# A change to a kernel

A Trainium2 kernel in raw Bass. Each change is traced through the code before it is run; then its result is given, and at the end why.

## The inputs

From the reference program:

~~~python
kernel_name = 'mk_metaformer_d4_conv_nhwc128_r4_5825f9'
~~~

The reference program's inputs, by name, type and shape:

~~~text
x: float32 [32, 16, 16, 32]
L0_conv_w_qkv: float32 [32, 384]
L0_conv_w_out: float32 [128, 32]
L0_conv_b_out: float32 [32]
L0_conv_ln_scale: float32 [32]
L0_ffn_sigma: float32 [16]
L0_ffn_phi: float32 [1024, 16]
L0_ffn_M_u: float32 [4, 3, 32, 32]
L0_ffn_M_phi_plus: float32 [4, 16, 32, 32]
L0_ffn_M_phi_minus: float32 [4, 16, 32, 32]
L0_ffn_log_weights: float32 [4]
L0_ffn_gumbel: float32 [4]
L1_conv_Wa1: float32 [32, 16]
L1_conv_ba1: float32 [16]
L1_conv_Wa2: float32 [32, 16]
L1_conv_ba2: float32 [16]
L1_conv_Wb1: float32 [32, 16]
L1_conv_bb1: float32 [16]
L1_conv_Wb2: float32 [32, 16]
L1_conv_bb2: float32 [16]
L1_conv_ln2_g: float32 [16]
L1_conv_ln2_b: float32 [16]
L1_conv_Wg: float32 [32, 32]
L1_conv_bg: float32 [32]
L1_conv_Wz: float32 [16, 32]
L1_conv_bz: float32 [32]
L1_ffn_W: float32 [32, 32]
L1_ffn_V: float32 [32, 32]
L1_ffn_gamma: float32 [32]
L1_ffn_beta: float32 [32]
L2_conv_W: float32 [9, 32, 32]
L2_ffn_gate_w: float32 [16, 32]
L2_ffn_gate_b: float32 [16]
L2_ffn_weight1: float32 [16, 33, 128]
L2_ffn_weight2: float32 [16, 129, 32]
L3_conv_W: float32 [9, 32, 32]
L3_ffn_W: float32 [32, 32]
L3_ffn_V: float32 [32, 32]
L3_ffn_gamma: float32 [32]
L3_ffn_beta: float32 [32]
~~~

## The kernel

This version passes the check below. Parts that the changes do not touch are left out, as marked.

~~~python
import math
from contextlib import ExitStack
import numpy as np
import concourse.bass as bass
from concourse import mybir
F32 = mybir.dt.float32
I32 = mybir.dt.int32
ALU = mybir.AluOpType
ACT = mybir.ActivationFunctionType
AX = mybir.AxisListType.X
P = 128
B, H, W, C = 32, 16, 16, 32
T = H * W
NQ = P // C
G = B // NQ
NT = T // NQ
CH = 4
BANK = G * T // CH
# ... lines 19 to 21 left out
HEADS, DH = 4, 32
# ... lines 23 to 49 left out
FILTER_ROWS = [(at + to, rows) for at in (0, 64)
               for to, rows in ((0, slice(0, KF)), (KF, slice(64, 64 + AR)), (KF + AR, slice(KF + AR, 64)))]
SPEC_ROWS = [(at + to, rows) for at in (0, 64)
             for to, rows in ((0, slice(0, KF)), (KF, slice(64, 64 + AR)), (32, slice(32, 32 + KF)))]
# ... lines 54 to 60 left out
CONSTS = [("centre", P), ("mean32", P), ("ident", P), ("quarter", P), ("ones", 1), ("par16", 8)]
# ... lines 62 to 82 left out
def build(nc, force_steps=False, **d):
    x, out = d["x"], d["out"]
    with ExitStack() as ctx:
# ... lines 86 to 92 left out
        xn = sb("xn", [P, G * T])
        xnQ = xn[:, :].rearrange("p (g t) -> p g t", g=G)
        xnH = xR[:, :, :].rearrange("p t b -> p (t b)").rearrange("p (h g w) -> p h g w", h=H, g=G)
        sq = sb("sq", [P, 2, BANK])
        lnv = sb("lnv", [P, 2, BANK])
        rs = sb("rs", [P, 2, BANK])
# ... lines 99 to 103 left out
        AT_FFT = AT_TOEP + N_TOEP
        AT_W2 = AT_FFT + N_FFT + N_PHI + T
        arena = sb("arena", [P, AT_W2 + N_W])
        bank = ctx.enter_context(nc.psum_tensor("bank", [P, 8, BANK], F32))
        def pack(name, parts):
            tile = sb("sb_" + name, [P, width(parts)])
            at, cols = 0, {}
            for part, n in parts:
                cols[part] = tile[:, at:at + n]
                at += n
            return tile, cols
# ... lines 115 to 117 left out
        ident, ones, quarter = c_["ident"], c_["ones"], c_["quarter"]
# ... lines 119 to 123 left out
        wvo = sb("wvo", [P, NQ, P])
# ... lines 125 to 137 left out
        c_, at_ = {}, AT_FFT
        for part, n_ in W_FFT:
            c_[part] = arena[:, at_:at_ + n_]
            at_ += n_
# ... lines 142 to 144 left out
        phi_f = arena[:, at_:at_ + N_PHI]
        phi_t = arena[:, at_ + N_PHI:at_ + N_PHI + T].rearrange("p (k n) -> p k n", k=2)
# ... lines 147 to 152 left out
        sq_t = attn_scratch[:, 0:2 * BANK].rearrange("p (k n) -> p k n", k=2)
# ... lines 154 to 159 left out
        r_stu = attn_scratch[:, 6144:6144 + BANK]
# ... lines 161 to 176 left out
        def S(name):
            if name not in s:
                s[name] = sem(name)
            return s[name]
# ... lines 181 to 186 left out
        def flat(a, j):
            return a[:, j * BANK:(j + 1) * BANK]
# ... lines 189 to 231 left out
        def centre_tok(pe, j):
            for g in (2 * j, 2 * j + 1):
                for h in range(2):
                    at_ = 2 * (g % 2) + h
                    last = pe.matmul(bank[:, j, at_ * P:at_ * P + P], xQ[:, g, HT * h:HT * h + HT], centre,
# ... lines 237 to 244 left out
        def ln_apply_rows(dve, k, j, first_row=None):
            i = ln_at(k) + j
            dve.wait_ge(S("ln_rstd"), i + 1)
            to = flat(xn, j).rearrange("p (n q g) -> p q n g", q=NQ, g=G)
            of, by = (a.rearrange("p (q n g) -> p q n g", q=NQ, g=G) for a in (bank[:, j, :], rs[:, i % 2, :]))
            rest = slice(0, QT)
            if first_row is not None:
                dve.tensor_tensor(first_row.rearrange("p w (q g) -> p q w g", q=NQ), of[:, :, 0:NQ, :], by[:, :, 0:NQ, :],
                                  ALU.mult).then_inc(S("row_done"), 1)
                rest = slice(NQ, QT)
            dve.tensor_tensor(to[:, :, rest, :], of[:, :, rest, :], by[:, :, rest, :], ALU.mult).then_inc(S("ln_applied"), 1)
        def ln_square(act, i):
            act.wait_ge(S("ln_centred"), i + 1)
            if i >= 2:
                act.wait_ge(S("ln_var"), i - 1)
            act.activation(sq[:, i % 2, :], bank[:, centre_bank(i), :], ACT.Square).then_inc(S("ln_squared"), 1)
        def ln_rstd(act, i):
            act.wait_ge(S("ln_var"), i + 1)
            if i >= 2:
                act.wait_ge(S("ln_rstd"), i - 1)
            act.activation(lnv[:, i % 2, :], bank[:, var_bank(i), :], ACT.Ln, bias=LN_EPS[norm_of(i)])\
                .then_inc(S("ln_logged"), 1)
            act.wait_ge(S("ln_logged"), i + 1)
            if i >= 2:
                act.wait_ge(S("ln_applied"), i - 1)
            act.activation(rs[:, i % 2, :], lnv[:, i % 2, :], ACT.Exp, scale=-0.5).then_inc(S("ln_rstd"), 1)
        def ln_act(act, k):
            ln_square(act, ln_at(k))
            for j in range(CH):
                if j + 1 < CH:
                    ln_square(act, ln_at(k) + j + 1)
                ln_rstd(act, ln_at(k) + j)
        def ln_dve(dve, k, apply=None):
            for j in range(CH):
                i = ln_at(k) + j
                dve.wait_ge(S("ln_rstd"), i + 1)
                if apply is None:
                    dve.tensor_tensor(flat(xn, j), bank[:, j, :], rs[:, i % 2, :], ALU.mult)\
                        .then_inc(S("ln_applied"), 1)
                else:
                    apply(j, i)
        at = [0, attn_scratch]
        def cut(n):
            at[0] += n
            assert at[0] <= (9216 if at[1] is attn_scratch else 24000)
            return at[1][:, at[0] - n:at[0]]
        def buf(n, k=2):
# ... lines 292 to 298 stand in the diff
        cwt = cut(2 * NQ * 64).rearrange("p (k g c) -> p k g c", k=2 * NQ, c=C)
        nkm = cut(32)
        kz = cut(32)
        rkz = cut(32)
        qm = cut(32).rearrange("p (k n) -> p k n", k=2)
        qz = cut(32).rearrange("p (k n) -> p k n", k=2)
        qrz = cut(32).rearrange("p (k n) -> p k n", k=2)
        yb = xR[:, :, :].rearrange("p t b -> p (t b)")
        U = CH * NQ
        XM_END = 12288
        at[:] = [0, arena]
        a_bd = cut(64 * 8 * 16).rearrange("p (m g i) -> p m g i", m=64, g=8)
        ab_pre = cut(2048)
        xm = cut(G * T)
        assert at[0] == XM_END
        xmQ = by_batch(xm)
        a_in = cut(1024)
        b_in = cut(1024)
        a_s = cut(1024)
        b_s = cut(2048).rearrange("p (m h) -> p m h", h=2 * W)
        zc = cut(1024)
        gate = cut(2048)
        zq = ab_pre[:, 0:1024]
        zn = ab_pre[:, 1024:2048]
        z_cols = zn
        zT = a_bd.rearrange("p m g i -> p (m g i)")[:, 0:1024]
        upd = a_bd.rearrange("p m g i -> p (m g i)")[:, 2048:4096]
        zst = cut(4 * 64).rearrange("p (k n) -> p k n", k=4)
        at[0] = 0
        y_ = cut(G * RES * (PASS + 1)).rearrange("p (h r n g) -> p h r n g", h=2, r=RES, g=HALF)
        z_ = cut(G * T).rearrange("p (h r n g) -> p h r n g", h=2, r=RES, g=HALF)
        y_old = cut(PASS * G).rearrange("p (h n g) -> p h n g", h=2, g=HALF)
        moved = cut(2)
        yT = cut(2 * G * PASS).rearrange("p (k g c) -> p k g c", k=2, g=G)
        bst = cut(CH * 6).rearrange("p (k n) -> p k n", n=6)
        mv = cut(2)
        rst = cut(16)
        at[0] = XM_END
        carry = cut(H * 6 * B).rearrange("p (h w b) -> p h w b", h=H, w=6)
        at[0] = 0
        ex = cut(1024).rearrange("p (j t) -> p j t", j=4)
# ... lines 340 to 372 left out
        FIRST_OUT, LAST_OUT = slice(LAST_RES + 1, RES), slice(0, LAST_RES + 1)
# ... lines 374 to 385 left out
        def load_x(engine, half, qs):
            gs = slice(G // 2 * half, G // 2 * half + G // 2)
            for q in qs:
                engine.dma_start(xN[C * q:C * q + C, gs, :, :],
                                 x.rearrange("(g q) (h v) w c -> q (h v w) g c", q=NQ, v=1)
                                 [q].rearrange("(r k) g c -> r g k c", k=8)[:, gs]).then_inc(S(f"x_in{half}"), 16)
        @block.sync
        def _(sp):
# ... lines 394 to 400 left out
            load("consts_in", consts[:, 2 * P:], d["consts"][:, 2 * P:])
# ... lines 402 to 425 left out
        def _(pool):
# ... lines 427 to 431 left out
            link(pool.memset(wvo[:, :, :], 0.0))
# ... lines 433 to 441 left out
            def spread_turn(m):
                pool.wait_ge(S("filt_sb"), m + 1)
                for w_ in (1, 0):
                    to = slice(0, 2 * C if w_ else P)
# ... lines 446 to 448 left out
            for u in range(U):
# ... lines 450 to 484 left out
            def experts():
# ... lines 486 to 489 left out
                def diagonal(j):
                    pool.wait_ge(S("moe_sum"), j + 1)
                    link(pool.tensor_scalar(share_d[:, j, :], ident, mo[:, 8 + j:9 + j], None, ALU.mult))
# ... lines 493 to 503 left out
        def _(pe):
            mm = pe.matmul
            def full(ps, lhsT, rhs):
                return mm(ps, lhsT, rhs, start=True, stop=True)
            def keep_busy(n, k, cols=BANK):
                for _ in range(n):
                    full(bank[:, k, 0:cols], ident, consts[:, 0:cols])
            pe.wait_ge(S("zeroed"), WVO_ZERO)
            for _ in range(BUSY_START):
                full(bank[:, 4, :], wvo[:, 0, :], wvo[:, :, :])
# ... lines 514 to 523 left out
            def filters(m):
                if m == 0:
                    pe.wait_ge(S("phi_cols"), 1)
                    pe.wait_ge(S("wm_seg"), 1)
                    pe.wait_ge(S("phi_f"), 1)
                else:
                    pe.wait_ge(S("filt_sb"), m)
                two = [slice(64 * half, 64 * half + 64) for half in range(2)]
                wm = wm_raw.rearrange("p f (d e) -> p f d e", e=C)
                for k in range(4):
                    for half in range(2):
                        full(bank[C * k:C * k + C, 4 + half, 0:2 * FREQ], wm[two[half], 0, :, C // 2 * half + m],
                             phi_f[two[half], 2 * FREQ * k:2 * FREQ * k + 2 * FREQ])
                for k in range(4):
                    for half in range(2):
                        w_e = wm[two[half], max(1, k), :, C // 2 * half + m]
                        if k < 2:
                            full(bank[C * k:C * k + C, 4 + half, 2 * FREQ:4 * FREQ], w_e,
                                 phi_f[two[half], 2 * FREQ * (k + 2):2 * FREQ * (k + 2) + 2 * FREQ])
                        else:
                            last = full(bank[C * k:C * k + C, 4 + half, 2 * FREQ:2 * FREQ + LAGS], w_e,
                                        phi_cols[two[half], 0:LAGS])
                last.then_inc(S("filt_ps"), 1)
            def filter_lags():
                pe.wait_ge(S("phi_cols"), 1)
                for k in range(2):
                    last = pe.transpose(bank[:, 4, k * HT:(k + 1) * HT], phi_cols[:, k * HT:(k + 1) * HT], ident)
                last.then_inc(S("phi_t_ps"), 1)
            def filter_spectra():
                pe.wait_ge(S("w_fft_in"), 16)
                pe.wait_ge(S("phi_t"), 1)
                mm(bank[:, 4, :], phi_t[:, 0, :], f_far, start=True, stop=False)
                mm(bank[:, 4, :], phi_t[:, 1, :], f_near, start=False, stop=True)
                full(bank[:, 5, :], phi_t[:, 0, :], f_near).then_inc(S("phi_f_ps"), 1)
            pe.wait_ge(S("w_attn_in"), 16)
            full(bank[:, 1, 0:P], wv_t, wo_bd).then_inc(S("wvo_ps"), 1)
            def attn_proj(u):
                j, q = divmod(u, NQ)
                pe.wait_ge(S("ln_applied"), j + 1)
                if u >= 1:
                    pe.wait_ge(S("k_exp"), u)
                full(bank[:, 0, :], wk[:, q, :], flat(xn, j)).then_inc(S("k_ps"), 1)
                if u == 0:
                    ln_spread(pe, 2)
# ... lines 568 to 586 stand in the diff
                    pe.wait_ge(S("ln_logged"), CH)
                    pe.wait_ge(S("consts_in"), 16)
                if u >= 1:
                    pe.wait_ge(S("k_rows"), u)
# ... lines 591 to 607 stand in the diff
                pe.wait_ge(S("q_norm"), NQ * (j + 1))
                if j >= 1:
                    pe.wait_ge(S("attn_y"), j)
                for g in range(2):
                    for q in range(NQ):
                        u = NQ * j + q
                        last = full(bank[C * q:C * q + C, 7, g * T:(g + 1) * T], cwt[:, u % (2 * NQ), g, :],
                                    qn[:, u % QN, g * T:(g + 1) * T])
                last.then_inc(S("attn_ps"), 1)
            def centre_y(j):
# ... lines 618 to 623 stand in the diff
                    filter_lags()
                if 0 <= i - 1 < U:
                    attn_mid(i - 1)
# ... lines 627 to 633 stand in the diff
                    pe.wait_ge(S("filt_sb"), C // 2)
                    keep_busy(BUSY_DRAIN, 4)
                if i >= 3 and (i - 3) % NQ == NQ - 1:
                    attn_out((i - 3) // NQ)
                for m in filter_turn(i, 1):
                    filters(m)
                if i == U:
                    centre_y(0)
                if i == U + 1:
                    pe.wait_ge(S("filt_sb"), C // 2)
                    centre_y(1)
                    ln_spread(pe, CH)
            centre_y(2)
            ln_spread(pe, CH + 1)
            centre_y(3)
            ln_spread(pe, CH + 2)
            def token_chunk(j):
                pe.wait_ge(S("x_attn"), j + 1)
                centre_tok(pe, j)
            def transform(g):
                pe.wait_ge(S("x_tok"), g // 2 + 1)
                if g >= 7:
                    pe.wait_ge(S("x_f_dve"), 1)
                for q in range(NQ):
                    for k in range(4):
                        last = full(bank[C * k:C * k + C, DFT_BANKS[g], FREQ * q:FREQ * q + FREQ],
                                    x_tok[:, g, k // 2, C * q:C * q + C], f_tok[:, k % 2, :])
                last.then_inc(S("x_f_ps"), 1)
            token_chunk(0)
            ln_spread(pe, CH + 3)
            token_chunk(1)
            token_chunk(2)
            token_chunk(3)
            transform(0)
            transform(1)
            centre_rows(pe)
            transform(2)
            transform(3)
            pe.wait_ge(S("x_f_act"), 1)
            ln_spread(pe, ln_at(2))
            transform(4)
# ... lines 675 to 679 left out
            def onto(k, lo, hi, lhs, at, start=False, stop=False, **kw):
                return mm(bank[:, k, lo * B:hi * B], lhs, xn[:, at * B:(at + hi - lo) * B], start=start, stop=stop, **kw)
            def segment(seg, lo, hi):
                pe.wait_ge(S(f"toep{seg}_in"), 16 * NQ)
                for m in range(hi):
                    t0 = max(lo, m)
                    last = onto(6, t0, hi, lag(seg, m), t0 - m, start=(m == 0 and seg == 3), stop=(m == hi - 1),
                                skip_group_check=True)
                return last
            def frequencies(k0, rows, w):
                y_ps = bank[:, k0:k0 + 4, :].rearrange("p k n -> p (k n)")
                for n in range(FREQ // NQ):
                    for k in range(NQ):
                        f = FREQ // NQ * k + n
                        last = full(y_ps[C * k:C * k + C, 2 * C * n:2 * C * n + 2 * C], x_fb[rows, f, :],
                                    w[rows, f // FI, f % FI, :, :])
                last.then_inc(S("y_f_ps"), 1)
            def way_back(y, at, gs, k, ts):
                n = ts.stop - ts.start
                for g in gs:
                    for r in range(2):
                        for q in range(NQ):
                            last = mm(bank[C * q:C * q + C, k, (g - at) * n:(g - at) * n + n], y[:, r, :, NQ * g + q],
# ... lines 703 to 709 left out
            frequencies(0, slice(0, P), w_fr[0])
            segment(2, 8, 16).then_inc(S("stu_ps"), 1)
            pe.wait_ge(S("y_f"), 4)
            way_back(y_f, 0, range(0, 4), 0, slice(0, HT))
            way_back(y_f, 4, range(4, 8), 1, slice(0, HT))
            pe.wait_ge(S("stu_rows"), 1)
            frequencies(4, slice(0, 2 * C), w_fr[1])
            pe.wait_ge(S("x_stu"), 1)
            for r in range(NQ):
                for q in range(NQ):
                    last = full(bank[C * q:C * q + C, 0, r * P:(r + 1) * P], ident[:, C * r:C * r + C],
# ... lines 721 to 728 left out
            way_back(y_f2, 0, range(G), 1, slice(T // 4, T // 2))
# ... lines 730 to 732 left out
            def a_columns(ms):
                for m in ms:
                    pe.wait_ge(S("ln_applied"), ln_at(LN_TRI) + TRI_ORDER.index(m // 4) + 1)
                    last = full(bank[:, m // 4, (m % 4) * P:(m % 4 + 1) * P],
# ... lines 737 to 748 left out
            for m in range(16):
                last = full(bank[:, 4 + m // 4, (m % 4) * P:(m % 4 + 1) * P], xm[:, m * P:(m + 1) * P], wb)
# ... lines 751 to 753 left out
            for j in range(CH):
                last = full(bank[:, j, :], wg, flat(xm, j))
# ... lines 756 to 761 left out
            for m in range(64):
                at, part = m // 8, m % 8 // 2
                last = mm(bank[C * part:C * part + C, 4 + at // 4, (at % 4) * P:(at % 4 + 1) * P], b_s[:, m, :],
# ... lines 765 to 767 left out
            for m in range(8):
                pe.wait_ge(S("z_cols_sb"), m // 4 + 1)
                last = pe.transpose(bank[:, 4 + m // 4, (m % 4) * P:(m % 4 + 1) * P], z_cols[:, m * P:(m + 1) * P], ident)
                if m % 4 == 3:
                    last.then_inc(S("z_ps"), 1)
            full(bank[:, 6, 0:1], wz_rows, b2).then_inc(S("bz_ps"), 1)
            keep_busy(BUSY_TRI[2], 7)
            pe.wait_ge(S("bz2"), 1)
            for m in range(8):
                pe.wait_ge(S("z_n"), m // 4 + 1)
                last = pe.transpose(bank[:, 6 + m // 4, (m % 4) * P:(m % 4 + 1) * P], zn[:, m * P:(m + 1) * P],
                                    ident)
# ... lines 780 to 785 left out
            for jj in range(16):
                for q in range(NQ):
                    last = full(bank[C * q:C * q + C, jj // 4, (jj % 4) * P:(jj % 4 + 1) * P], wz[:, jj % 8, :],
# ... lines 789 to 791 left out
            def wx(i, k, j):
                pe.wait_ge(S("ln_applied"), ln_at(k) + j + 1)
                full(bank[:, j, :], rwt[i], flat([xn, xm][i], j)).then_inc(S("wx_ps"), 1)
# ... lines 795 to 806 left out
            def last_rows(to, by, onto=True):
                for r in range(NQ):
                    for q in range(NQ):
                        last = mm(bank[C * q:C * q + C, to, r * P:(r + 1) * P], by[:, C * r:C * r + C],
                                  carry[:, H - NQ:H, 1:5, G * q:G * q + G], start=not onto, stop=True, skip_group_check=onto)
                return last
            def rnn(i, k):
# ... lines 814 to 817 left out
                full(bank[:, 4, 0:1], quarter, mv[:, 0:1]).then_inc(S("bn_mean"), 1)
                keep_busy(BUSY_BN[1], 7)
                pe.wait_ge(S("bn_var_in"), i + 1)
                full(bank[:, 5, 0:1], quarter, rst[:, 2:3]).then_inc(S("bn_var"), 1)
                if i == 0:
                    keep_busy(BUSY_BN[2], 7)
                else:
                    last_rows(back_bank(1), ident, onto=False).then_inc(S("back_ps"), 1)
# ... lines 826 to 828 left out
                def drive(s, h):
                    mm(place(s, h), ident, z_[:, h, s % RES, :, :], start=True, stop=False)
# ... lines 831 to 835 left out
                for s_ in range(STEPS):
                    for h in range(2):
                        if s_ > 0:
                            pe.wait_ge(S(f"step_y{i}{h}"), s_)
                        mm(place(s_, h), rvt[i], before(h, s_ % RES), start=False, stop=True)\
# ... lines 841 to 851 left out
                full(bank[0:1, 3, 0:1], moved[:, 1:2], ones[:, 0:1]).then_inc(S("settled_sum"), 1)
# ... lines 853 to 857 left out
                with pe.If(by_steps != 0):
                    with pe.Fori(0, PASS) as n8:
                        for r in range(RES):
                            mm(bank[:, 6 + r % 2, 0:G], ident, z_[:, :, r, bass.ds(n8, 1), :], start=True, stop=False)
                            pe.wait_ge(S(f"y_step{i}"), n8 * RES + (r + 1))
                            y_at = y_[:, :, RES - 1, bass.ds(n8, 1), :] if r == 0 else y_[:, :, r - 1, bass.ds(n8 + 1, 1), :]
                            mm(bank[:, 6 + r % 2, 0:G], rvt[i], y_at, start=False, stop=True).then_inc(S(f"v_step{i}"), 1)
                    if i == 1:
                        pe.wait_ge(S("y_step1"), T + 1)
                        for r in range(RES):
                            if r >= 1:
                                pe.wait_ge(S("rows_again"), r)
                            for g in range(G):
                                to = bank[0:PASS, 4 + g // HALF, (g % HALF) * P:(g % HALF + 1) * P]
                                mm(to, y_[:, g // HALF, r, 1:PASS + 1, g % HALF], ident, start=True, stop=False)
                                last = mm(to, x4[:, r % NQ, r // NQ::2, g], ident, start=False, stop=True)
                            last.then_inc(S("sums_again"), 1)
                    if i == 0:
# ... lines 876 to 878 left out
                        full(bank[0:1, 3, 0:1], moved[:, 1:2], ones[:, 0:1]).then_inc(S("v_step0"), 1)
                        pe.wait_ge(S("y_step0"), T + 2)
                        full(bank[:, var_bank(ln_at(k + 1)), :], mean32, sq[:, ln_at(k + 1) % 2, :]).then_inc(S("v_step0"), 1)
            def scan(i, k):
# ... lines 883 to 893 left out
                def rows_back(j, rs_):
                    for r in rs_:
                        for q in range(NQ):
                            last = full(bank[C * q:C * q + C, j, r * P:(r + 1) * P], ident[:, C * r:C * r + C],
# ... lines 898 to 903 left out
                for h in range(1, H):
                    pe.wait_ge(S("row_done"), H * i + h)
                    for w, (lo, hi) in ((1, (0, 4)), (0, (1, 4)), (2, (0, 3))):
                        last = mm(bank[:, 4 + h % 2, B * lo:B * hi], band[i][:, w, :], carry[:, h - 1, w + lo:w + hi, :],
                                  start=(w == 1), stop=(w == 2), skip_group_check=True)
# ... lines 909 to 914 left out
                    elif j >= 1:
                        ln_spread(pe, ln_at(k + 1) + j - 1)
                        if j == 2:
                            mm(bank[:, 3, :], centre, four_rows(x_in, 3), start=True, stop=False, skip_group_check=True)
# ... lines 919 to 929 left out
                if i == 0:
                    pe.wait_ge(S("ln_applied"), ln_at(k + 1) + 1)
                    mm(bank[:, back_bank(0), :], ident, four_rows(x_in, 3), start=True, stop=False, skip_group_check=True)
                    last_rows(back_bank(0), ident).then_inc(S("back_ps"), 1)
# ... lines 934 to 937 left out
            def experts():
                pe.wait_ge(S("ln_applied"), ln_at(7))
                for j in range(4):
                    for gg in range(2):
                        last = full(bank[64 * gg:64 * gg + 64, 4 + j, 0:T], gwc, xmQ[:, 2 * j + gg, :])
                    last.then_inc(S("gate_l"), 1)
                pe.wait_ge(S("x_back"), CH)
                for g in range(G):
                    for h in range(2):
                        last = pe.transpose(bank[:, g // 2, (2 * (g % 2) + h) * P:(2 * (g % 2) + h + 1) * P],
                                            xmQ[:, g, h * P:(h + 1) * P], ident)
# ... lines 949 to 952 left out
                def turn_shares(j):
# ... lines 954 to 957 left out
                    for h in range(2):
                        to = bank[:, 4 if (j, h) == (3, 1) else 4 + j, T + h * P:T + (h + 1) * P]
                        last = full(to, pm[:, j, h * P:(h + 1) * P], share_d[:, j, :])
                    last.then_inc(S("pmt_ps"), 1)
                def pool_tokens(j):
# ... lines 963 to 969 left out
                    for g in (2 * j, 2 * j + 1):
                        for h in range(2):
                            last = mm(bank[:, 0, g * 64:(g + 1) * 64], xtok[:, g, h, :],
# ... lines 973 to 979 left out
                mm(bank[0:C, 1, :], ident[0:C, 0:C], w2b.rearrange("p (o e) -> p o e", o=1).to_broadcast([C, B, E]),
                   start=True, stop=False, skip_group_check=True)
# ... lines 982 to 984 left out
                for e in range(E):
                    half = slice(64 * (e % 2), 64 * (e % 2) + C + 1)
                    last = full(bank[:, 2 + e % 2, e // 2 * 2 * B:(e // 2 + 1) * 2 * B], w1[half, e // 2, :],
                                pool_[half, e // 2:e // 2 + 2, :])
# ... lines 989 to 991 left out
                for e in range(E):
                    last = mm(bank[0:C, 1, e:E * B:E], w2[:, e, :], hid[:, e % 2, e // 2, :],
                              start=False, stop=(e == E - 1), skip_group_check=True)
                last.then_inc(S("expert_ps"), 1)
                keep_busy(BUSY_EXPERTS[3], 3, 2 * P)
                for half in range(2):
                    pe.wait_ge(S("eo_bd"), half + 1)
                    for g in range(4 * half, 4 * half + 4):
                        rows = slice(64 * (g % 2), 64 * (g % 2) + 64)
                        last = full(bank[:, 4 + g % 4, half * T:half * T + T], moD[rows, g // 2, :, :], pm[rows, g // 2, :])
# ... lines 1002 to 1008 left out
        @block.scalar
        def _(act):
            n = [0]
            def link(ins):
                n[0] += 1
                ins.then_inc(S("act_step"), 1)
                act.wait_ge(S("act_step"), n[0])
            def lnexp():
                act.preload_act_table_set("natural_log_exp_and_others")
            def filter_setup():
                act.wait_ge(S("w_stu_in"), 16 * len(FILTER_ROWS))
                link(act.activation(sig4[:, :], sigma, ACT.Ln))
                link(act.activation(sig4[:, :], sig4[:, :], ACT.Exp, scale=0.25))
                for at, sign in ((0, 1.0), (32, -1.0), (64, 1.0), (96, -1.0)):
                    last = act.activation(odd_sig4[at:at + 32, :], sig4[at:at + 32, :], ACT.Copy, scale=sign)
                last.then_inc(S("sig4"), 1)
            for half in range(2):
                load_x(act, half, (2, 3))
            lnexp()
            act.wait_ge(S("fw_z"), 1)
            act.activation(fw[:, 1, :], fw[:, 0, :], ACT.Exp, bias=fw[:, 2, 0:1], accum_out=fw[:, 2, 1:2])\
                .then_inc(S("fw_exp"), 1)
            ln_square(act, 0)
            ln_square(act, 1)
            ln_rstd(act, 0)
            ln_square(act, 2)
            ln_rstd(act, 1)
            ln_square(act, 3)
            act.wait_ge(S("wvo_ps"), 1)
            act.wait_ge(S("zeroed"), WVO_ZERO)
            for q in range(NQ):
                rows = slice(C * q, C * q + C)
                last = act.activation(wvo[rows, q, :], bank[rows, 1, 0:P], ACT.Copy, scale=DH ** -0.5 / T)
            last.then_inc(S("wvo"), 1)
            ln_rstd(act, 2)
            def a_k(u):
                act.wait_ge(S("k_max"), u + 1)
                if u >= 2:
                    act.wait_ge(S("k_tr"), u - 1)
                for g in range(2):
                    last = act.activation(kE[:, u % 2, g * T:(g + 1) * T], bank[:, 0, g * T:(g + 1) * T], ACT.Exp,
# ... lines 1050 to 1060 stand in the diff
                    act.wait_ge(S("q_norm"), u - 1)
                act.activation(qe[:, u % 2, :], qb[:, u % 2, :], ACT.Exp).then_inc(S("q_exp"), 1)
# ... lines 1063 to 1069 stand in the diff
                act.activation(flat(yb, j), bank[:, 7, :], ACT.Identity, bias=bout).then_inc(S("attn_y"), 1)
            def a_filters(m):
                act.wait_ge(S("filt_ps"), m + 1)
                act.activation(filt[2 * C:, AR:, m::C // 2].rearrange("p t e -> p e t"),
                               bank[2 * C:, 4:6, 2 * FREQ:2 * FREQ + LAGS], ACT.Copy)
                if m >= TURNS:
                    act.wait_ge(S("spectra"), 2 * (m - TURNS + 1))
                act.activation(turned[0:2 * C, 1, m % TURNS, :, :], bank[0:2 * C, 4:6, 2 * FREQ:4 * FREQ], ACT.Copy)
                act.activation(turned[:, 0, m % TURNS, :, :], bank[:, 4:6, 0:2 * FREQ], ACT.Copy)\
                    .then_inc(S("filt_sb"), 1)
            for i in range(U + 3):
                if 0 <= i - 1 < U:
                    a_q(i - 1)
                    a_kn(i - 1)
                if i < U:
                    a_k(i)
                if i == FILT_FROM - 2:
                    act.wait_ge(S("phi_t_ps"), 1)
                    act.activation(phi_t, bank[:, 4, 0:T].rearrange("p (k n) -> p k n", k=2), ACT.Copy).then_inc(S("phi_t"), 1)
                if i == FILT_FROM - 1:
                    act.wait_ge(S("phi_f_ps"), 1)
                    act.activation(phi_f, bank[:, 4:6, :].rearrange("p k n -> p (k n)"), ACT.Copy)\
                        .then_inc(S("phi_f"), 1)
                for m in filter_turn(i, 0):
# ... lines 1094 to 1101 stand in the diff
                    act.wait_ge(S("w_spec_in"), 16 * len(SPEC_ROWS))
                    act.wait_ge(S("fw_done"), 1)
                    for n_ in (2 * (i - SCALE_FROM), 2 * (i - SCALE_FROM) + 1):
                        act.activation(wm_raw[:, n_, :], wm_raw[:, n_, :], ACT.Copy, scale=fw[:, 7, n_:n_ + 1])\
                            .then_inc(S("wm_scaled"), 1)
                for m in filter_turn(i, 1):
                    a_filters(m)
                if i == U + 1:
                    ln_square(act, CH)
                    ln_square(act, CH + 1)
                    ln_rstd(act, CH)
                if i >= 3 and (i - 3) % NQ == NQ - 1:
                    a_y((i - 3) // NQ)
            def tok_square(j):
                act.wait_ge(S("tok_centred"), j + 1)
                if j >= 2:
                    act.wait_ge(S("tok_sum"), j - 1)
                act.activation(sq_t[:, j % 2, :], bank[:, j, :], ACT.Square).then_inc(S("tok_squared"), 1)
            def tok_rstd(j):
                act.wait_ge(S("tok_sum"), j + 1)
                js = slice(16 * j, 16 * j + 16)
                link(act.activation(tst[:, 1, js], tst[:, 0, js], ACT.Ln, bias=LN_TOK, scale=1.0 / C))
                act.activation(tst[:, 2, js], tst[:, 1, js], ACT.Exp, scale=-0.5).then_inc(S("tok_rstd"), 1)
            def keep_spectrum(g):
                act.wait_ge(S("x_f_ps"), g + 1)
                act.activation(x_f[:, g, :, :], bank[:, DFT_BANKS[g], :].rearrange("p (q f) -> p q f", q=NQ), ACT.Copy).then_inc(S("x_f_act"), 1)
            ln_square(act, CH + 2)
            ln_rstd(act, CH + 1)
            ln_square(act, CH + 3)
            ln_rstd(act, CH + 2)
            tok_square(0)
            ln_rstd(act, CH + 3)
            tok_square(1)
            tok_rstd(0)
            tok_square(2)
            tok_rstd(1)
            tok_square(3)
            tok_rstd(2)
            tok_rstd(3)
            keep_spectrum(0)
# ... lines 1142 to 1147 left out
            act.activation(r_stu, bank[:, 6, :], ACT.Copy).then_inc(S("stu_rows"), 1)
# ... lines 1149 to 1162 left out
            def blocks_of_a(gs):
                for g in gs:
                    ins = act.activation(a_bd[:, :, g, :], a_s.rearrange("p (m i) -> p m i", i=16), ACT.Copy,
# ... lines 1166 to 1178 left out
            for k in range(2):
                act.wait_ge(S("z_cols"), k + 1)
                act.activation(flat(z_cols, k), bank[:, 4 + k, :], ACT.Copy).then_inc(S("z_cols_sb"), 1)
# ... lines 1182 to 1186 left out
            for k in range(2):
                act.wait_ge(S("z_var"), k + 1)
                of_half = slice(32 * k, 32 * k + 32)
                link(act.activation(zst[:, 2, of_half], zst[:, 1, of_half], ACT.Ln, bias=LN_TOK, scale=1.0 / CT))
                act.activation(zst[:, 3, of_half], zst[:, 2, of_half], ACT.Exp, scale=-0.5).then_inc(S("z_rstd"), 1)
            for k in range(2):
                act.wait_ge(S("z_tr"), k + 1)
                act.activation(flat(zT, k), bank[:, 6 + k, :], ACT.Copy).then_inc(S("z_t"), 1)
            ln_act(act, LN_RNN)
            def rnn(i, k):
# ... lines 1197 to 1200 left out
                if i == 1:
                    act.wait_ge(S("back_ps"), 2 * CH)
                    act.activation(sq[:, 0, :], bank[:, back_bank(1), :], ACT.Copy).then_inc(S("back_sb"), 1)
# ... lines 1204 to 1218 left out
                with act.If(by_steps != 0):
# ... lines 1220 to 1235 left out
                    else:
                        act.wait_ge(S("stored"), 16 * NQ)
                        for r in range(RES):
                            act.wait_ge(S("sums_again"), r + 1)
                            for h in range(2):
                                for q in range(NQ):
                                    last = act.activation(
                                        xN[C * q:C * q + C, HALF * h:HALF * h + HALF, r, :],
                                        bank[0:PASS, 4 + h, :].rearrange("p (g m) -> p g m", g=HALF)[:, :, C * q:C * q + C],
                                        ACT.Copy)
# ... lines 1246 to 1252 left out
            def scan(i, k):
# ... lines 1254 to 1264 left out
                if i == 0:
                    act.wait_ge(S("back_ps"), CH)
                    act.activation(four_rows(x4, 3), bank[:, back_bank(0), :].rearrange("p (r n g) -> p r n g", r=NQ, g=G), ACT.Copy)\
# ... lines 1268 to 1274 left out
            def expert_tokens(j):
                act.wait_ge(S("xtok_ps"), j + 1)
                act.activation(xtok[:, 2 * j:2 * j + 2].rearrange("p g h n -> p (g h n)"), bank[:, j, :], ACT.Copy)\
                    .then_inc(S("xtok_a"), 1)
            def expert_pmt(j, h=2):
                act.wait_ge(S("pmt_ps"), j + 1)
                act.activation(pmt[:, j, 0:h, :].rearrange("p h n -> p (h n)"), bank[:, 4 + j, T:T + h * P], ACT.Copy)\
# ... lines 1282 to 1295 left out
            for q in range(2):
                for par in range(2):
                    last = act.activation(pooled_to(q, par), pooled_of(q, par), ACT.Copy)
# ... lines 1299 to 1307 left out
        def _(dve):
# ... lines 1309 to 1326 left out
                for f in range(1, FRACS):
                    link(dve.tensor_tensor(fw[:, 5, f:f + 1], fw[:, 5, f - 1:f], fw[:, 4, f - 1:f], ALU.max))
                link(dve.tensor_tensor(fw[:, 4, :], fw[:, 4, :], fw[:, 5, :], ALU.is_gt))
                link(dve.tensor_tensor(fw[:, 6, :], fw[:, 4, :], fw[:, 3, :], ALU.subtract))
                dve.tensor_tensor(fw[:, 7, :], fw[:, 6, :], fw[:, 3, :], ALU.add).then_inc(S("fw_done"), 1)
            fraction_logits()
            fraction_choice()
            for g in range(G):
                if g == G // 2:
                    fraction_weights()
                if g % (G // 2) == 0:
                    dve.wait_ge(S(f"x_in{g // (G // 2)}"), 16 * NQ)
                last = dve.transpose(xQ[:, g, :].rearrange("p (r k) -> p k r", k=8), xN[:, g, :, :])
                if g % 2:
                    last.then_inc(S("xq_in"), 1)
            def apply_x(j):
                dve.wait_ge(S("ln_rstd"), j + 1)
                dve.tensor_tensor(flat(xn, j), bank[:, centre_bank(j), :], rs[:, j % 2, :], ALU.mult)\
                    .then_inc(S("ln_applied"), 1)
            apply_x(0)
            def v_k(u):
                dve.wait_ge(S("k_ps"), u + 1)
                dve.tensor_reduce(out=nkm[:, 2 * u:2 * u + 2],
                                  in_=bank[:, 0, :].rearrange("p (g t) -> p g t", g=2),
                                  axis=AX, op=ALU.max, negate=True).then_inc(S("k_max"), 1)
            def v_q(u):
                dve.wait_ge(S("q_ps"), u + 1)
                link(dve.tensor_reduce(out=qm[:, u % 2, :], in_=bank[:, 2, :].rearrange("p (k r) -> p k r", r=32),
                                       axis=AX, op=ALU.max, negate=True, apply_transpose=True))
                if u >= 2:
                    dve.wait_ge(S("q_exp"), u - 1)
                link(dve.transpose(qb[:, u % 2, :].rearrange("p (k r) -> p k r", r=32),
                                   qm[:, u % 2, :].rearrange("p (k o) -> p k o", o=1).to_broadcast([P, 16, 32])))
                dve.tensor_tensor(qb[:, u % 2, :], bank[:, 2, :], qb[:, u % 2, :], ALU.add).then_inc(S("q_shift"), 1)
            def v_qw(u):
                dve.wait_ge(S("q_exp"), u + 1)
                link(dve.tensor_reduce(out=qz[:, u % 2, :], in_=qe[:, u % 2, :].rearrange("p (k r) -> p k r", r=32),
                                       axis=AX, op=ALU.add, apply_transpose=True))
                link(dve.reciprocal(qrz[:, u % 2, :], qz[:, u % 2, :]))
                if u >= QN:
                    dve.wait_ge(S("attn_ps"), (u - QN) // NQ + 1)
# ... lines 1368 to 1373 stand in the diff
                if u >= 2 * NQ:
                    dve.wait_ge(S("attn_ps"), u // NQ - 1)
                rz = rkz[:, 2 * u:2 * u + 2].rearrange("p (g o) -> p g o", o=1).to_broadcast([P, 2, C])
# ... lines 1377 to 1382 stand in the diff
                    apply_x(1)
                    apply_x(2)
                if 0 <= i - 1 < U:
# ... lines 1386 to 1391 stand in the diff
                    v_ctx(i - 2)
            def attn_apply(j, i):
                dve.tensor_tensor(flat(xn, j), bank[:, j, :], rs[:, i % 2, :], ALU.mult).then_inc(S("ln_applied"), 1)
                dve.wait_ge(S("ln_applied"), i + 1)
                dve.scalar_tensor_tensor(out=flat(xQf, j), in0=flat(xn, j), scalar=lnsc,
                                         in1=flat(xQf, j), op0=ALU.mult, op1=ALU.add).then_inc(S("x_attn"), 1)
            def tok_sum(j):
                dve.wait_ge(S("tok_squared"), j + 1)
                dve.tensor_reduce(out=tst[:, 0, 16 * j:16 * j + 16], in_=sq_t[:, j % 2, :].rearrange("p (m c) -> p m c", c=C),
                                  axis=AX, op=ALU.add).then_inc(S("tok_sum"), 1)
            def tok_apply(j):
                dve.wait_ge(S("tok_rstd"), j + 1)
                r_ = tst[:, 2, 16 * j:16 * j + 16].rearrange("p (m o) -> p m o", o=1).to_broadcast([P, 16, C])
                dve.tensor_tensor(x_tok[:, 2 * j:2 * j + 2, :, :].rearrange("p g h (q c) -> p (g h q) c", c=C),
                                  bank[:, j, :].rearrange("p (m c) -> p m c", c=C), r_, ALU.mult).then_inc(S("x_tok"), 1)
            def keep_spectrum(g):
                dve.wait_ge(S("x_f_ps"), g + 1)
                dve.tensor_copy(x_f[:, g, :, :], bank[:, DFT_BANKS[g], :].rearrange("p (q f) -> p q f", q=NQ)).then_inc(S("x_f_dve"), 1)
            def rows_apply():
                i = ln_at(2)
                dve.wait_ge(S("ln_rstd"), i + 1)
                dve.tensor_tensor(xn[:, 0:BANK].rearrange("p (n q g) -> p q g n", q=NQ, g=G),
                                  bank[:, CH, :].rearrange("p (q g n) -> p q g n", q=NQ, g=G),
                                  rs[:, i % 2, :].rearrange("p (q g n) -> p q g n", q=NQ, g=G), ALU.mult)\
                    .then_inc(S("ln_applied"), 1)
            for j in range(CH):
                dve.wait_ge(S("ln_rstd"), CH + j + 1)
                attn_apply(j, CH + j)
                if j >= 2:
                    tok_sum(j - 2)
            for j in range(CH):
                if j < 2:
                    tok_sum(j + 2)
                tok_apply(j)
            keep_spectrum(1)
            keep_spectrum(3)
            rows_apply()
            keep_spectrum(5)
            keep_spectrum(7)
            def turn_products(i, y):
                dve.wait_ge(S("y_f_ps"), i + 1)
                y_in = bank[:, 4 * i:4 * i + 4, :].rearrange("p k n -> p (k n)").rearrange("p (n r e) -> p r e n", r=2, e=C)
                for k in range(4):
                    es = slice(C // 2 * (k % 2), C // 2 * (k % 2) + C // 2)
                    dve.transpose(y[:, k // 2, es, :], y_in[:, k // 2, es, :]).then_inc(S("y_f"), 1)
            turn_products(0, y_f)
            for half in range(2):
                dve.wait_ge(S("back_f"), half + 1)
                late = xQ[:, 4 * half:4 * half + 4, HT:T]
                last = dve.tensor_tensor(late, bank[:, half, :].rearrange("p (g t) -> p g t", g=4), late, ALU.add)
# ... lines 1442 to 1462 left out
            def add_ab_bias(k, half):
                dve.wait_ge(S("ab_ps"), 2 * k + (half if k else 1 - half) + 1)
                first = 4 * k + 2 * half
                return dve.tensor_tensor(pre4[:, 32 * half:32 * half + 32, :],
# ... lines 1467 to 1519 left out
            def normalise_cols(k):
                n = ln_at(LN_RNN) + k
                dve.wait_ge(S("ln_rstd"), n + 1)
                dve.tensor_tensor(flat(xn, k), bank[:, k, :], rs[:, n % 2, :], ALU.mult).then_inc(S("ln_applied"), 1)
# ... lines 1524 to 1594 left out
            def scan(i, k):
# ... lines 1596 to 1612 left out
                for h in range(1, H):
                    dve.wait_ge(S("row_ps"), (H - 1) * i + h)
                    dve.scalar_tensor_tensor(out=carry[:, h, 1:5, :],
                                             in0=bank[:, 4 + h % 2, 0:P].rearrange("p (w b) -> p w b", b=B), scalar=0.0,
                                             in1=xn[:, h * P:(h + 1) * P].rearrange("p (w b) -> p w b", b=B),
# ... lines 1618 to 1632 left out
            def experts():
# ... lines 1634 to 1678 left out
                for half in range(2):
                    js = slice(2 * half, 2 * half + 2)
# ... lines 1681 to 1686 left out
                for j in range(CH):
                    for half in range(2):
                        x_ = four_rows(x4, j)[:, :, :, 4 * half:4 * half + 4]
                        new = bank[:, 4:8, half * T + TC * j:half * T + TC * j + TC].rearrange("p b (n r) -> p r n b", r=NQ)
# ... lines 1691 to 1696 left out
def lay_out(x, **w):
# ... lines 1698 to 1722 left out
    mean = blocks(np.full((C, C), 1.0 / C, f))
    consts = {"centre": blocks(np.eye(C, dtype=f) - f(1.0 / C)), "mean32": mean, "ident": eye,
# ... lines 1725 to 1727 left out
    attn = {"wv_t": np.tile(qkv[:, 2 * P:].T, (1, NQ)),
            "wo_bd": by_block(w["L0_conv_w_out"].reshape(HEADS, C, C)),
# ... lines 1730 to 1777 left out
~~~

## The check

Each version is built for the chip and then run in the instruction-level simulator with its race detector on. The run must end, and the outputs must be finite and agree with the reference within bounds. A version can fail by a data race, a semaphore race, a deadlock, NaN or inf, wrong values, a read of memory that it has not written, or a refusal by the build. The simulator fills memory that was never written with NaN and refuses most reads of bytes that still belong to an earlier tile.

## Change 1, to the kernel above

~~~diff
--- before.py
+++ after.py
@@ -292,7 +292,8 @@
             return cut(n * k).rearrange("p (k n) -> p k n", k=k)
         kE = buf(BANK)
         kN = buf(BANK)
-        vo = buf(BANK)
+        xt = buf(BANK)
+        kx = buf(P)
         qb = buf(BANK)
         qe = buf(BANK)
         qn = buf(BANK, QN)
@@ -568,19 +569,21 @@
                     ln_spread(pe, 3)
                     pe.wait_ge(S("ln_logged"), 3)
                     pe.wait_ge(S("wvo"), 1)
-            def attn_q_v(u):
+            def attn_q(u):
                 j, q = divmod(u, NQ)
                 if u >= 1:
                     pe.wait_ge(S("q_shift"), u)
                 full(bank[:, 2, :], wq[:, q, :], flat(xn, j)).then_inc(S("q_ps"), 1)
+                if q == 0:
+                    if u == 0:
+                        pe.wait_ge(S("consts_in"), 16)
+                    else:
+                        pe.wait_ge(S("kx_sb"), u - 1)
+                    for i in range(4):
+                        last = pe.transpose(bank[:, 1, i * P:(i + 1) * P], xn[:, j * BANK + i * P:j * BANK + (i + 1) * P], ident)
+                    last.then_inc(S("xt_ps"), 1)
                 for m in filter_turn(u, 0):
                     filters(m)
-                if u >= 1:
-                    pe.wait_ge(S("v_sb"), u)
-                for i in range(4):
-                    last = full(bank[:, 1, i * P:(i + 1) * P], xn[:, j * BANK + i * P:j * BANK + (i + 1) * P],
-                                wvo[:, q, :])
-                last.then_inc(S("v_ps"), 1)
             def attn_mid(u):
                 pe.wait_ge(S("k_exp"), u + 1)
                 if u == 0:
@@ -591,17 +594,25 @@
                 for i in range(4):
                     last = pe.transpose(bank[:, 3, i * P:(i + 1) * P], kE[:, u % 2, i * P:(i + 1) * P], ident)
                 last.then_inc(S("k_tr"), 1)
+            def attn_kx(u):
+                j, q = divmod(u, NQ)
+                pe.wait_ge(S("k_rows"), u + 1)
+                pe.wait_ge(S("xt_sb"), min(CH, (u + 1) // NQ + 1))
+                if u >= 1:
+                    pe.wait_ge(S("kx_sb"), u)
+                for half in range(2):
+                    for g in range(2):
+                        at_ = (2 * g + half) * P
+                        last = mm(bank[C * g:C * g + C, 1, 0:P], xt[:, j % 2, at_ + C * q:at_ + C * q + C],
+                                  kN[:, u % 2, at_:at_ + P], start=(half == 0), stop=(half == 1), skip_group_check=True)
+                last.then_inc(S("kx_ps"), 1)
             def attn_ctx(u):
-                pe.wait_ge(S("k_rows"), u + 1)
-                pe.wait_ge(S("v_sb"), u + 1)
+                pe.wait_ge(S("kx_sb"), u + 1)
                 if u >= 1:
                     pe.wait_ge(S("ctx_sb"), u)
-                for g in range(2):
-                    for half in range(2):
-                        for h in range(HEADS):
-                            cols = slice((2 * g + half) * P + C * h, (2 * g + half) * P + C * h + C)
-                            last = mm(bank[C * h:C * h + C, 6, g * C:(g + 1) * C], kN[:, u % 2, cols], vo[:, u % 2, cols],
-                                      start=(half == 0), stop=(half == 1))
+                for h in range(HEADS):
+                    of_h = slice(C * h, C * h + C)
+                    last = full(bank[of_h, 6, 0:2 * C], kx[0:2 * C, u % 2, of_h], wvo[0:2 * C, 0:2, of_h])
                 last.then_inc(S("ctx_ps"), 1)
             def attn_out(j):
                 pe.wait_ge(S("ctx_sb"), NQ * (j + 1))
@@ -618,6 +629,8 @@
                 pe.wait_ge(S("attn_y"), j + 1)
                 ln_centre(pe, CH + j, flat(yb, j))
             for i in range(U + 3):
+                if 0 <= i - 2 < U:
+                    attn_kx(i - 2)
                 if i < U:
                     attn_proj(i)
                 if i == FILT_FROM - 2:
@@ -627,7 +640,7 @@
                 if i == FILT_FROM - 1:
                     filter_spectra()
                 if i < U:
-                    attn_q_v(i)
+                    attn_q(i)
                 if 0 <= i - 2 < U:
                     attn_ctx(i - 2)
                 if i == U:
@@ -1050,11 +1063,6 @@
                                           bias=nkm[:, 2 * u + g:2 * u + g + 1],
                                           accum_out=kz[:, 2 * u + g:2 * u + g + 1])
                 last.then_inc(S("k_exp"), 1)
-            def a_v(u):
-                act.wait_ge(S("v_ps"), u + 1)
-                if u >= 2:
-                    act.wait_ge(S("ctx_ps"), u - 1)
-                act.activation(vo[:, u % 2, :], bank[:, 1, :], ACT.Copy).then_inc(S("v_sb"), 1)
             def a_q(u):
                 act.wait_ge(S("q_shift"), u + 1)
                 if u >= 2:
@@ -1063,7 +1071,7 @@
             def a_kn(u):
                 act.wait_ge(S("k_tr"), u + 1)
                 if u >= 2:
-                    act.wait_ge(S("ctx_ps"), u - 1)
+                    act.wait_ge(S("kx_ps"), u - 1)
                 act.activation(kN[:, u % 2, :], bank[:, 3, :], ACT.Copy).then_inc(S("k_rows"), 1)
             def a_y(j):
                 act.wait_ge(S("attn_ps"), j + 1)
@@ -1094,8 +1102,6 @@
                     a_filters(m)
                 if i == 0:
                     ln_rstd(act, 3)
-                if i < U:
-                    a_v(i)
                 if i == 1:
                     filter_setup()
                 if i in (SCALE_FROM, SCALE_FROM + 1):
@@ -1368,6 +1374,12 @@
                 dve.transpose(qn[:, u % QN, :].rearrange("p (k r) -> p k r", r=32),
                               qrz[:, u % 2, :].rearrange("p (k o) -> p k o", o=1).to_broadcast([P, 16, 32]))\
                     .then_inc(S("q_weight"), 1)
+            def v_kx(u):
+                dve.wait_ge(S("kx_ps"), u + 1)
+                dve.tensor_copy(kx[0:2 * C, u % 2, :], bank[0:2 * C, 1, 0:P]).then_inc(S("kx_sb"), 1)
+            def v_xt(j):
+                dve.wait_ge(S("xt_ps"), j + 1)
+                dve.tensor_copy(xt[:, j % 2, :], bank[:, 1, :]).then_inc(S("xt_sb"), 1)
             def v_ctx(u):
                 link(dve.reciprocal(rkz[:, 2 * u:2 * u + 2], kz[:, 2 * u:2 * u + 2]))
                 dve.wait_ge(S("ctx_ps"), u + 1)
@@ -1377,6 +1389,8 @@
                 dve.tensor_tensor(cwt[:, u % (2 * NQ), :, :], bank[:, 6, 0:2 * C].rearrange("p (g c) -> p g c", g=2), rz,
                                   ALU.mult).then_inc(S("ctx_sb"), 1)
             for i in range(U + 2):
+                if 0 <= i - 2 < U:
+                    v_kx(i - 2)
                 if i < U:
                     v_k(i)
                 if i == 0:
@@ -1386,6 +1400,8 @@
                     v_qw(i - 1)
                 if i < U:
                     v_q(i)
+                if i < U and i % NQ == 0:
+                    v_xt(i // NQ)
                 if i == 0:
                     apply_x(3)
                 if 0 <= i - 2 < U:
~~~

### Trace

1. The hunks in order.
- Scratch: `vo = buf(BANK)` becomes `xt = buf(BANK)` plus `kx = buf(P)`. Later cuts move by 256 columns.
- PE `attn_q`: every fourth unit transposes an `xn` chunk into bank 1 (`xt_ps`). The V product and its `v_sb` wait are gone.
- PE `attn_kx(u)`: new, writes partitions 0 to 63 of bank 1, columns 0:128 (`kx_ps`).
- PE `attn_ctx`: now `kx` times `wvo` into bank 6.
- PE loop: `attn_kx(i - 2)` opens the trip, and `attn_q` replaces `attn_q_v`.
- ACT: `a_v` and its call are removed. `a_kn` waits on `kx_ps` instead of `ctx_ps`.
- DVE: `v_kx` (`kx_sb`) opens trips 2 to 17, and `v_xt` (`xt_sb`) follows `v_q` on trips 0, 4, 8 and 12.

2. Does the scratch still fit `assert at[0] <= 9216`? The cuts are kE 1024, kN 1024, xt 1024, kx 256, qb 1024, qe 1024, cwt 512 and six small ones of 32, which is 6080 columns without `qn`. `qn` takes 512*QN, and QN's value is left out. The earlier version had 5824 + 512*QN and passed, so QN is at most 6. With QN = 6 the new sum is 9152 columns, or 36608 bytes against 36864. The assert holds for every QN the old code allowed.

3. Is the algebra the same? `wvo` is zeroed, then ACT writes `wvo[rows, q, :]` from the same rows of bank 1. `wv_t` is `np.tile(..., (1, NQ))`, so each 32-row group holds the same matrix M. Old context: sum over tokens of kN[t, 32h+d] times (x_q M)[t, 32h+o]. New `kx[32g+c, 32h+d]` is the sum over tokens of xt[t, 32q+c] times kN[t, 32h+d]. `wvo[0:2C, 0:2, of_h]` has M in rows 0:32 of slot 0 and rows 32:64 of slot 1, with zeros off the diagonal. The product gives column g*32+o with only group g's rows contributing. The scale sits in `wvo` as before. The values agree apart from rounding order.

4. Do the block indices match? `xt` block i is the transpose of `xn` columns j*512 + 128i, and kN block i is that of kE. `at_ = (2 * g + half) * P` selects i = 2g+half in both. For u = 6, j = 1 and q = 2, so slot 1 and columns at_+64 to at_+95 are used. The shapes are lhsT [128, 32], rhs [128, 128], out [32, 128]. In `attn_ctx`, lhsT is [64, 32], rhs [64, 2, 32] and out [32, 64]. Both operands start at partition 0, and the outputs start at 0, 32, 64 or 96. All are legal.

5. Can the interleaved groups in `attn_kx` destroy each other? The order is g0 start, g1 start, g0 add, g1 add. The PSUM page of the Trainium skill states that a start clears written bits over the bank times the quadrants written, and that groups in different quadrants are independent. g = 0 writes partitions 0-31 and g = 1 writes 32-63. Neither clears the other.

6. Bank 1, first trips. PE trip 0: `attn_proj(0)` waits `wvo` >= 1, so ACT's read of bank 1 is over, and `ln_logged` >= 3. The transposes wait `consts_in`, which brings `ident`, and read chunk 0 after `ln_applied` >= 1. `v_xt(0)` waits `xt_ps` >= 1. `attn_kx(0)` on trip 2 overwrites bank 1 only after `xt_sb` >= 1. `attn_kx(1)` waits `kx_sb` >= 1. Each reader is closed before the next writer.

7. Bank 1 around a chunk change. On trip 4, `attn_kx(2)` runs, then `attn_q(4)` waits `kx_sb` >= 3, which is the read of kx(2). It transposes chunk 1 (`xt_ps` = 2). On trip 5, `attn_kx(3)` waits min(4, 4//4+1) = 2 on `xt_sb`, so DVE has emptied the bank. For u = 7 the wait is 3 and for u = 11 it is 4. For u = 15, min(4, 5) = 4 is reachable, since `v_xt` runs four times.

8. Is `xt` overwritten too early? kx(3) on trip 5 is the last reader of slot 0. `v_xt(2)` waits `xt_ps` >= 3, set by transposes on trip 8. The TensorE page says matmuls complete in program order, and DVE has also waited `kx_ps` >= 4 in `v_kx(3)`. That slot is free.

9. Is `kx` double-buffered soundly? `v_kx(u)` overwrites what `attn_ctx(u-2)` read on PE trip u. It waits for `kx_ps` = u+1 from trip u+2, later on the same queue. `attn_ctx` waits `kx_sb` >= u+1 before reading. Only partitions 0:64 are written, and only those are read.

10. Does the changed wait in `a_kn` still guard kN? kN's only reader is now `attn_kx`. `a_kn(2)` overwrites slot 0 and waits `kx_ps` >= 1, which is kx(0). For u = 15 it waits 14, which is kx(13). Correct slots.

11. Deadlock? On trip 0, DVE puts `v_xt(0)` before `apply_x(3)`. PE's transposes need only chunk 0, and `ln_spread(pe, 3)` comes ahead of them, so nothing waits on `apply_x(3)`. On trip 4, PE's `kx_sb` >= 3 needs DVE to begin trip 4, so DVE must finish trip 3. That needs `ctx_ps` >= 2 from PE trip 3, plus q_ps from earlier PE work and q_exp from ACT. `attn_kx(2)` needs `k_rows` >= 3, from ACT trip 3 after PE trip 3's `attn_mid(2)`. `attn_kx(3)` needs `v_xt(1)`, which follows `v_q(4)`, both fed on PE trip 4. No cycle. On the last trips, PE 17 issues kx(15) and DVE 17 consumes it.

12. What did the removed `v_sb` wait and `a_v` order besides V? Bank 6's first context write formerly followed `v_sb`. It now follows `kx_sb` >= 1, issued on DVE after every `apply_x`, so it is at least as late. `attn_apply` shows `centre_y(1)` lands in bank 1. It runs at the end of trip 17, after `attn_ctx(15)` waited `kx_sb` >= 16, so DVE's read is done.

13. Does `v_ctx`'s early `reciprocal` of `kz` still follow ACT? For i < U, `v_k(i)` waits `k_ps` i+1, which follows `k_exp` >= i. At i = 17, `v_kx(15)` depends on kN(15), made after k_exp(15). Covered.

14. Remaining doubts. Whether a left-out line still waits on `v_sb` or `v_ps` cannot be seen, nor can the later scratch views at lines 154 to 159. The later views that are printed (`sq_t`, `r_stu`) are filled after attention. `kx` and `xt` copies are fp32 PSUM to SBUF on DVE, which is legal.

15. Weighing: no printed line leads to a fault. The riskiest new access is the sharing of bank 1 by the `xt` transposes and the `kx` sums. It is closed by `pe.wait_ge(S("kx_sb"), u - 1)` on one side and `pe.wait_ge(S("xt_sb"), min(CH, (u + 1) // NQ + 1))` on the other. The forecast is a pass, with the rest of the doubt on unseen lines.

Verdict before the run: it passes the check (chance of passing: 88 in 100).

### Result

The version passed the check. It also gave the right result on a Trainium2 chip.

## Why change 1 passed

A near version failed with a data race:

~~~text
PsumBankConflict: PSUM bank conflict (core 0): DVE READ(bank) and the earlier PE WRITE(bank) both use PSUM bank 1, partitions 0-31, and nothing orders them: the earlier instruction is PE instruction #78 and engine DVE is only synchronized with PE instructions through #71.
Prior Instruction I-460 :  PE Matmult out=[dt.float32@bank_set+512:[[4096, 32], [1, 128]]] in=[dt.float32@attn_scratch_set+1664:[[9216, 128], [1, 128]], dt.float32@attn_scratch_set+2272:[[9216, 128], [1, 32]]] start_tensor_calc=False stop_tensor_calc=True tile_size=(128, 32) tile_position=(0, 0) 
[cut]
~~~

From that version to this one:

~~~diff
--- before.py
+++ after.py
@@ -598,5 +598,5 @@
                 j, q = divmod(u, NQ)
                 pe.wait_ge(S("k_rows"), u + 1)
-                pe.wait_ge(S("xt_sb"), j + 1)
+                pe.wait_ge(S("xt_sb"), min(CH, (u + 1) // NQ + 1))
                 if u >= 1:
                     pe.wait_ge(S("kx_sb"), u)
~~~

The easiest place to break was bank 1 at a chunk change. On PE trip 4, `attn_q(4)` transposes chunk 1 into bank 1, and DVE empties it in `v_xt(1)` on its own trip 4. On PE trip 5, `attn_kx(3)` writes `bank[C * g:C * g + C, 1, 0:P]`. It still belongs to chunk 0 (j = 0), yet it must wait for the copy of chunk 1. Its `kx_sb` >= 3 wait is already met by then. The line that holds is `pe.wait_ge(S("xt_sb"), min(CH, (u + 1) // NQ + 1))`: for u = 3 it asks for 2.

The near version asked for `j + 1` = 1, met since trip 0. Its message names a PE write to bank 1, partitions 0-31, unordered with a DVE read. The operands narrow the unit down to two. Offset 2272 is `xt` start 2048 + 128 + 96, so slot 0, half 1, q = 3. Offset 1664 is `kN` start 1024 + 512 + 128, an odd unit. That is u = 3 or 11, likely 3, against the read in `v_xt`.

At u = 15 the `min` caps the wait at 4, since only four `xt_sb` increments exist.

The rule comes from the PSUM page and the message: two engines on one bank and quadrant must be ordered.

The trace in hindsight. The forecast was right. Step 7 decided it: it ran u = 3 to a wait of 2, and u = 15 to the cap of 4. Step 15 then named the same line that the near version lacks.

Step 11 has one false phrase: "nothing waits on `apply_x(3)`". `attn_proj(12)` waits `ln_applied` >= 4, which that call supplies; it holds for trip 0, and the no-cycle finding stands.

Step 14 rested on left-out lines: a leftover wait on `v_sb` or `v_ps`, and the scratch views. The simulator pass settles both for the checker, and the correct chip result shows no hang there. Step 2 left QN unseen but bounded it soundly.

To carry over. When two uses with different periods share one PSUM bank, and one is issued a pipeline stage later, count the wait by what last wrote the bank in issue order, not by the index of the data being consumed, and run the trip at each period change and the last one.
